# A change to a kernel

A Trainium2 kernel in raw Bass. Each change is traced through the code before it is run; then its result is given, and at the end why.

## The inputs

The reference program's inputs, by name, type and shape:

~~~text
x: float32 [8, 64, 256]
ctx_1024: float32 [8, 1024, 256]
mask_BxSxS2_ik1: int32 [8, 64, 1024]
L0_xattn_w_q: float32 [256, 256]
L0_xattn_w_k: float32 [256, 256]
L0_xattn_w_v: float32 [256, 256]
L0_xattn_w_o: float32 [256, 256]
L0_xattn_b_q: float32 [256]
L0_xattn_b_k: float32 [256]
L0_xattn_b_v: float32 [256]
L0_xattn_b_o: float32 [256]
L0_attn_log_dt: float32 [256, 1]
L0_attn_inv_w_real: float32 [256, 16]
L0_attn_w_imaginary: float32 [256, 16]
L0_attn_B: float32 [256, 16, 2]
L0_attn_P: float32 [1, 256, 16, 2]
L0_attn_C: float32 [256, 16, 2]
L0_attn_D: float32 [256]
L0_ffn_keys: float32 [16, 256]
L0_ffn_w1: float32 [16, 1024, 256]
L0_ffn_b1: float32 [16, 1024]
L0_ffn_w2: float32 [16, 256, 1024]
L0_ffn_b2: float32 [16, 256]
L0_ffn_rw: float32 [16, 256]
L0_ffn_rb: float32 [16]
L1_xattn_gamma: float32 [256]
L1_xattn_beta: float32 [256]
L1_attn_W_in: float32 [1024, 256]
L1_attn_W_out: float32 [256, 512]
L1_attn_W_sB: float32 [16, 512]
L1_attn_W_sC: float32 [16, 512]
L1_attn_W_sD1: float32 [128, 512]
L1_attn_W_sD2: float32 [512, 128]
L1_attn_conv_w: float32 [512, 1, 4]
L1_attn_conv_b: float32 [512]
L1_attn_A_param: float32 [512, 16]
L1_attn_D_param: float32 [512]
L1_ffn_gate_w: float32 [8, 256]
L1_ffn_wg: float32 [8, 128, 256]
L1_ffn_wu: float32 [8, 128, 256]
L1_ffn_wd: float32 [8, 256, 128]
L1_ffn_sg: float32 [128, 256]
L1_ffn_su: float32 [128, 256]
L1_ffn_sd: float32 [256, 128]
~~~

## The kernel

This version passes the check below. Parts that the changes do not touch are left out, as marked.

~~~python
from contextlib import ExitStack
import concourse.bass as bass
import numpy as np
from concourse import mybir
F32 = mybir.dt.float32
F32R = mybir.dt.float32r
I32 = mybir.dt.int32
ACT = mybir.ActivationFunctionType
ALU = mybir.AluOpType
AX = mybir.AxisListType
P = 128
B, S, D = 8, 64, 256
KEYS = 1024
TOK = B * S
# ... lines 15 to 19 left out
PAIRS, PAIR_W = HPC // 2, 2 * DH
EPS = 1e-5
NSTATE, MODES = 16, 5
E0, TOP0, F0 = 16, 4, 1024
FC = F0 // P
# ... lines 25 to 29 left out
EW = 2 * DC * F0
UNITS = FC
OVER = E0 - 1
TILES = E0 + OVER
WB, HB, YB = 5, 4, 4
# ... lines 35 to 39 left out
SPREAD_AT = tuple(UNITS * i + u for i, u in ((2, 4), (3, 0), (3, 4)))
X_PIECES = (HOT, HOT + 4, 16, TILES)
GS = 2
# ... lines 43 to 46 left out
SPLIT1_AT = {GROUPS * m + g: 3 * (m - 1) + i for m in (1, 2) for i, g in enumerate((1, 4, 6))}
# ... lines 48 to 50 left out
WINDOW = P + P // 2
KEY_TURN = ((0, 1, 1), (1, 0, 0), (1, 0, 1), (1, 1, 0))
UNITS1 = CC * GROUPS
HELD_BANKS, Y_BANK, GATE_BANK = (0, 2), 2, 3
# ... lines 55 to 62 left out
UP_BANKS, LAST_UP_BANKS, DOWN_BANKS, TURN_BANK = (0, 1, 7, 3), (0, 1, 7), (4, 5), 6
# ... lines 64 to 66 left out
FRONT = (TC - 1) * P
STACKS = D // 64
STAGE_AT, PHASE_AT, PLAN_END = 51 * 1024, 83 * 1024, 207 * 1024
def columns(widths):
    at, out = 0, {}
    for name, width in widths:
        out[name] = (at, at + width)
        at += width
    return out, at
# ... lines 76 to 106 left out
def build(nc, d, out):
    ctx = ExitStack()
    with ctx:
# ... lines 110 to 115 left out
        place = {"common": base, "stage": base + STAGE_AT, "phase": base + PHASE_AT}
        ends = {"common": place["stage"], "stage": place["phase"], "phase": base + PLAN_END}
        def sb(region, name, shape, dt=F32):
            width = int(np.prod(shape[1:])) * 4
            at = place[region]
            place[region] = at + -(-width // 64) * 64
            assert place[region] <= ends[region], (name, region, place[region] - ends[region])
            return nc.alloc_sbuf_tensor_at(name, shape, dt, offset=at)
# ... lines 124 to 128 left out
        X = sb("common", "X", [P, TC, D])
# ... lines 130 to 143 left out
        raw_at = [place["stage"], place["stage"] + EW * 4]
        staged = [sb("stage", f"raw{k + 1}", [P, EW]) for k in range(2)]
        place["stage"] = base + STAGE_AT
# ... lines 147 to 150 left out
        top = place["phase"]
        ctx_raw = sb("phase", "ctx_raw", [P, DC, KEYS])
        w_kv = [[sb("phase", f"w_{n}_{part_of}", [P, DC, width], F32R) for part_of in ("hi", "lo")]
                for n, width in (("k", DC * WINDOW), ("v", D))]
        k_part = [sb("phase", f"k_{n}", [P, DC, KEYS], F32R) for n in ("hi", "lo")]
        V = [sb("phase", f"V{k}", [P, KC, D]) for k in range(2)]
        probs = [sb("phase", f"probs{k}", [P, KEYS]) for k in range(2)]
        probsT = [sb("phase", f"probsT{k}", [P, KC, PAIRS, P]) for k in range(DC)]
        w_k = [of[:].rearrange("p i (c n) -> p i c n", c=DC) for of in w_kv[0]]
        heads = sb("phase", "heads", [P, 2])
        bq = sb("phase", "bq", [P, DC])
        bk = sb("phase", "bk", [P, 2, DC])
        q_part = [sb("phase", f"q_{n}", [P, DC, TOK], F32R) for n in ("hi", "lo")]
        q_heads = [sb("phase", f"q_heads_{n}", [P, 2, DC, 2, S], F32R) for n in ("hi", "lo")]
        negmax_raw = [sb("phase", f"negmax_raw{k}", [P, 1]) for k in range(2)]
        negmax = [sb("phase", f"negmax{k}", [P, 1]) for k in range(2)]
        sums = [sb("phase", f"sums{k}", [P, PAIRS]) for k in range(DC)]
        inv_sums = [sb("phase", f"inv_sums{k}", [P, PAIRS]) for k in range(DC)]
        inv_diag = sb("phase", "inv_diag", [P, PAIRS, P])
        own = sb("phase", "own", [P, 2, S])
        attn = sb("phase", "attn", [P, DC, P])
        s4 = {n: sb("phase", "s4_" + n, [P, DC * NSTATE]) for n in ("wr", "wi", "ew")}
        s4v = sb("phase", "s4_v", [P, 7, DC * NSTATE])
        s4t = sb("phase", "s4_t", [P, DC * NSTATE])
        s4g = [sb("phase", f"s4_g{k}", [P, MODES, DC * NSTATE]) for k in range(6)]
        s4p = sb("phase", "s4_p", [P, 8, MODES * DC, NSTATE])
        s4s = sb("phase", "s4_s", [P, 14, MODES, DC])
        s4dt = sb("phase", "s4_dt", [P, DC])
        s4l = [sb("phase", f"s4_l{k}", [P, B, DC, MODES]) for k in range(2)]
        place["phase"] = top
        tap_diag = sb("phase", "tap_diag", [P, DC, B, P])
        raw_at += [place["phase"] + EW * 4 * k for k in range(3)]
        raw_at = raw_at[-1:] + raw_at[:-1]
        raw = staged + [sb("phase", f"raw{k % WB}", [P, EW]) for k in range(3, WB + 1)]
        raw = raw[-1:] + raw[:-1]
        mid_at = place["phase"]
        mid_hi = [sb("phase", f"mid_hi{k}", [P, P], F32R) for k in range(HB)]
        mid_lo = [sb("phase", f"mid_lo{k}", [P, P], F32R) for k in range(HB)]
        mid = [nc.alloc_sbuf_tensor_at(f"mid{k}", [P, P], F32, offset=mid_at + k * P * 4) for k in range(HB)]
        xT = [sb("phase", f"xT{k}", [P, DC, P]) for k in range(2)]
        y_tile = [sb("phase", f"y_tile{k}", [P, D]) for k in range(YB)]
        logits = sb("phase", "logits", [P, TC, E0])
        sumsq = sb("phase", "sumsq", [P, TC])
        largest = sb("phase", "largest", [P, TC, 8])
        above = sb("phase", "above", [P, TC, E0])
        tied = sb("phase", "tied", [P, TC, E0])
        more = sb("phase", "more", [P, TC])
        rb = sb("phase", "rb", [P, E0])
        best = sb("phase", "best", [P, TC])
        gate = sb("phase", "gate", [P, TC, E0])
        gateT = sb("phase", "gateT", [E0, TC, P])
        nth = sb("phase", "nth", [P, TC, E0])
        past = sb("phase", "past", [P, E0, TOP0 - 1])
        extra = sb("phase", "extra", [P, E0])
        extra_sum = sb("phase", "extra_sum", [P, E0])
        shift = sb("phase", "shift", [P, E0])
        shifted = sb("phase", "shifted", [P, TC, E0])
        slot = sb("phase", "slot", [P, TC, E0])
        slot_f = sb("phase", "slot_f", [P, TC, TOP0])
        ended = sb("phase", "ended", [1, OVER, E0])
        owner_f = sb("phase", "owner_f", [1, OVER])
        assert place["phase"] <= top + 72 * 1024, place["phase"] - top
# ... lines 213 to 223 stand in the diff
        share = sb("phase", "share", [P, LAST, TC])
        spreadT = [sb("phase", f"spreadT{k}", [P, TC, P]) for k in range(LAST)]
        place["phase"] = aliased + (X_PIECES[2] - HOT) * D * 4
        spread = [sb("phase", f"spread{k}", [P, TC, P]) for k in range(LAST)]
        place["phase"] = aliased
        y_rows = sb("phase", "y_rows", [P, TC * TOP0, D])
        place["phase"] = aliased
        squares = sb("phase", "squares", [P, TC, D])
        place["phase"] = aliased + 8 * 1024
        conv_act = sb("phase", "conv_act", [P, DC, TOK])
        place["common"], common_end = base, place["common"]
        zero = sb("common", "zero", [P, TILES * D // 8])
        inc = sb("common", "inc", [P, P])
        picked = sb("common", "picked", [P, E0, TC + 2])
        afresh = sb("common", "afresh", [P, E0, TC + 2])
        sel = sb("common", "sel", [P, TC, E0])
        passed = sb("common", "passed", [P, E0, TC + 2])
        pos = sb("common", "pos", [P, TC, E0])
        by_tile = sb("common", "by_tile", [P, E0])
        first_row = sb("common", "first_row", [P, E0])
        over_row = sb("common", "over_row", [P, E0])
        restart = sb("common", "restart", [P, TC, E0])
        earlier = sb("common", "earlier", [P, P + 1])
        slots = sb("common", "slots", [P, TC * TOP0], I32)
        owner = sb("common", "owner", [1, OVER], I32)
        gate_top = sb("common", "gate_top", [P, TC, TOP0])
        assert place["common"] <= base + FIRST_W * 4
        place["common"] = common_end
        bc_rows = nc.dram_tensor("bc_rows", (2, NSTATE, TOK), F32, kind="Internal").ap()
        x_slots = nc.dram_tensor("x_slots", (TILES * P, D), F32, kind="Internal").ap()
        y_slots = nc.dram_tensor("y_slots", (TILES * P, D), F32, kind="Internal").ap()
        place["phase"] = top
        place["stage"] = base + STAGE_AT
        mask = [sb("phase", f"mask{k}", [P, KEYS], I32) for k in range(2)]
        ctxT2, ctxN2 = [], []
        for p in range(TC):
            ctxT2.append(sb("phase" if p else "stage", f"ctxT2{p}", [P, 2, DC, KEYS]))
            if p == TC - 1:
                mask_at = place["phase"]
                mask += [sb("phase", f"mask{q}", [P, KEYS], I32) for q in range(2, TC)]
                assert mask_at >= aliased + (X_PIECES[2] - HOT) * D * 4 and place["phase"] <= aliased + (TILES - WB + 2 - HOT) * D * 4
            ctxN2.append(sb("phase" if p else "stage", f"ctxN2{p}", [P, 2, KC, D]))
        probs2 = [sb("phase", f"probs2{k}", [P, KEYS]) for k in range(2)]
        probsT2 = [sb("phase", "probsT20", [P, KC, P])]
        mask_add = [nc.alloc_sbuf_tensor_at(f"mask_add{p}", [P, KEYS], F32R, offset=(mask_at + (p - 2) * KEYS * 4 if p >= 2 else top + p * KEYS * 4))
                    for p in range(TC)]
        place["phase"] = top
        probsT2.append(sb("phase", "probsT21", [P, KC, P]))
        place["phase"] = top
        place["stage"] = base + STAGE_AT
        BCbc = sb("phase", "BCbc", [P, 2, NSTATE, TOK])
        Bbc, Cbc = BCbc[:, 0], BCbc[:, 1]
        aT = sb("phase", "aT", [P, CC, TOK])
        gT = sb("phase", "gT", [P, CC, TOK])
        delta = sb("phase", "delta", [P, CC, TOK])
        drive = sb("phase", "drive", [P, CC, TOK])
        gated_sum = sb("phase", "gated_sum", [P, TOK])
        units = {"conv": place["phase"]}
        a_pad = sb("phase", "a_pad", [P, CC, B, S + KER - 1])
        a_last = [a_pad[:].rearrange("p c b s -> p (c b s)")[:, k * TOK:(k + 1) * TOK] for k in range(KER - 1)]
        conv_acc = sb("phase", "conv_acc", [P, CC, TOK])
        units["end"] = place["phase"]
# ... lines 286 to 290 left out
        units["stage"], units["first"], units["late"] = place["stage"], base, top
        assert place["stage"] + 3 * FW * 4 <= ends["stage"] and units["end"] + 3 * FW * 4 <= ends["phase"]
# ... lines 293 to 298 left out
        wf = [nc.alloc_sbuf_tensor_at(f"wf{n}", [P, FW], F32, offset=raw_at1[n]) for n in range(E1)]
        f_lo = [nc.alloc_sbuf_tensor_at(f"f_lo{n}", [P, FW], F32R, offset=raw_at1[n]) for n in range(E1)]
        f_hi = [nc.alloc_sbuf_tensor_at(f"f_hi{n}", [P, FW], F32R, offset=hi_at1[n]) for n in range(E1)]
        place["phase"] = top + NSTATE * TOK * 4
        x1_hi = sb("phase", "x1_hi", [P, DC, TOK], F32R)
        x1_lo = sb("phase", "x1_lo", [P, DC, TOK], F32R)
        act_f = [sb("phase", f"act_f{k}", [P, TOK]) for k in range(FB)]
        hid_f = [sb("phase", f"hid_f{k}", [P, TOK]) for k in range(FB)]
        hid_hi = [sb("phase", f"hid_hi{k}", [P, TOK], F32R) for k in range(FB)]
        hid_lo = [sb("phase", f"hid_lo{k}", [P, TOK], F32R) for k in range(FB)]
        assert place["phase"] <= top + 2 * NSTATE * TOK * 4
        place["phase"] = unit("late", 5)
        logits1 = sb("phase", "logits1", [P, TC, ROUTED1])
        above1 = sb("phase", "above1", [P, TC, ROUTED1, ROUTED1])
        tied1 = sb("phase", "tied1", [P, TC, ROUTED1, ROUTED1])
        rank1 = sb("phase", "rank1", [P, TC, ROUTED1])
        best1 = sb("phase", "best1", [P, TC])
        gate1 = sb("phase", "gate1", [P, TC, E1])
        banks = ctx.enter_context(nc.psum_tensor("banks", [P, 8, 512], F32))
        def pb(i):
            return banks[:, i, :] if isinstance(i, int) else banks[:, bass.ds(i, 1), :].rearrange("p a n -> p (a n)")
# ... lines 320 to 323 left out
        raw_loaded = [sem(f"raw_loaded{k}") for k in range(WB)]
# ... lines 325 to 349 left out
        rows_turned, xT_ready, y_taken = (sem(n) for n in ("rows_turned", "xT_ready", "y_taken"))
        rows_loaded = [sem(f"rows_loaded{k}") for k in range(len(X_PIECES) - 1)]
        y_stored = [sem(f"y_stored{k}") for k in range(YB)]
# ... lines 353 to 356 left out
        mid_hi_ready, mid_lo_ready, mid_before = q_hi_ready, q_lo_ready, DC - PLAIN * UNITS
        w2_hi_ready, w2_lo_ready, w2_hi_before, w2_lo_before = w_hi_ready, w_lo_ready, 2 - 2 * PLAIN, 3 - 2 * PLAIN
        share_ready, spread_ready, spread_turned, spreadT_ready = inverted, diag_ready, spread_taken, masked_ready
        share_before = DC * B
        last_taken, last_before = q_done, DC
        up_done, gelu_done, down_done = sem("up_done"), sem("gelu_done"), sem("down_done")
        mask_loaded = sem("mask_loaded")
        ctxT2_loaded, ctxN2_loaded = raw_loaded[1:], rows_loaded + [zeroed]
        maskneg_ready, scores2_done, max2_ready, exp2_done = (
            sem(n) for n in ("maskneg_ready", "scores2_done", "max2_ready", "exp2_done"))
        turned2, left2_ready, right2_ready, mixed_done = (sem(n) for n in ("turned2", "left2_ready", "right2_ready", "mixed_done"))
        mixed_taken = sem("mixed_taken")
        early_turned, early_ready = sem("early_turned"), sem("early_ready")
        expa_ready, pads_ready, ag_done, a_ready, g_ready = (sem(n) for n in ("expa_ready", "pads_ready", "ag_done", "a_ready", "g_ready"))
        conv1_ready, a_silu, bc_done, bc_ready = (sem(n) for n in ("conv1_ready", "a_silu", "bc_done", "bc_ready"))
        low_done, low_ready, step_done, abs_ready, soft_ready, drive_ready = (
            sem(n) for n in ("low_done", "low_ready", "step_done", "abs_ready", "soft_ready", "drive_ready"))
        soft_taken, relu_ready, cut_ready = (sem(n) for n in ("soft_taken", "relu_ready", "cut_ready"))
        rows_landed = [sem(f"rows_landed{g}") for g in range(GROUPS)]
        bc_stored, bc_stored_before = raw_loaded[1], 16 * len(range(1, TILES, WB)) + 16
        decay_ready, inject_ready, scanned, shown_ready, shown_used, y_ready, gated_ready = (
            sem(n) for n in ("decay_ready", "inject_ready", "scanned", "shown_ready", "shown_used", "y_ready", "gated_ready"))
        gates_done = sem("gates_done")
        conv3_ready, conv3_before = gate_turned, 1
        c_landed = raw_loaded[2:2 + SPLIT_ROWS]
        first_tap, exp_soft, projected = (sem(n) for n in ("first_tap", "exp_soft", "projected"))
        out1_done = sem("out1_done")
        logits1_done, centred1, gate1_exp, gate1_ready = (sem(n) for n in ("logits1_done", "centred1", "gate1_exp", "gate1_ready"))
        f_hi_ready, f_lo_ready, x1_hi_ready, x1_lo_ready, gu_done, first_rows, silu1_ready, hid_ready = (
            sem(n) for n in ("f_hi_ready", "f_lo_ready", "x1_hi_ready", "x1_lo_ready", "gu_done", "first_rows", "silu1_ready", "hid_ready"))
        skip_made = first_rows
        hid_hi_ready, hid_lo_ready, down1_done, combined1 = (
            sem(n) for n in ("hid_hi_ready", "hid_lo_ready", "down1_done", "combined1"))
        def a_held(h, m):
            at = (m % 2) * TOK // 2 if h == 0 else 0
            return pb(A_BANKS[h][m])[:, at:at + TOK // 2]
        def silus(h, m):
            return SILU_ORDER.index((h, m)) + 1
        def lagged(y, a, k):
            y, a = (of.rearrange("p (b s) -> p b s", b=HALF_B) for of in (y, a))
            return y[:, :, KER - 1 - k:], a[:, :, 0:S - (KER - 1 - k)]
        def starts(m):
            return delta[:, m, :].rearrange("p (b s) -> p b s", b=B)[:, :, 0:1]
        def plain(i):
            return i < PLAIN or i >= COLD
# ... lines 402 to 407 stand in the diff
            return 16 * len(range(k, COLD, YB))
        def norm_of(k, t):
            return TC * (k - 1) + t + 1
        def value_at(b, v, last=False):
            return 8 * b + (len(FIRST_BANKS) + ((1, 3, 4, 5)[v] if last else 1 + 2 * v))
        def key_at(b, j):
            return 8 * b + (len(FIRST_BANKS) + 2 + 2 * j)
        def heads_at(pair, half):
            row = PAIR_W * ((pair + 2 * half) % PAIRS)
            return slice(row, row + PAIR_W)
        wf_loaded = [(s, 16) for s in loaded.values()] + [(ctx_loaded, 16 * B), (mask_loaded, 16 * TC), (raw_loaded[0], raw_loads(0))]
        assert len(wf_loaded) == E1
        def down_bank1(n):
            return {E1 - 3: 0, E1 - 2: 2}.get(n, 6)
        block = ctx.enter_context(nc.Block())
        @block.sync
        def _(sp):
            sp.dma_start(X[:], d["x"].rearrange("(c p) n -> p c n", p=P)).then_inc(loaded["x"], 16)
            sp.dma_start(table[:], d["table"]).then_inc(loaded["table"], 16)
            sp.dma_start(first[:], d["first"]).then_inc(loaded["first"], 16)
            sp.dma_start(ctx_raw[:], d["ctxT"][0]).then_inc(ctx_loaded, 16)
            sp.dma_start(rows[:], d["rows"]).then_inc(loaded["rows"], 16)
            sp.dma_start(later[:], d["later"]).then_inc(loaded["later"], 16)
            sp.dma_start(b2[:], d["b2"]).then_inc(loaded["b2"], 16)
            with sp.Fori(0, B - 1) as n:
                sp.wait_ge(ctx_lo_ready, DC * n + DC)
                sp.dma_start(ctx_raw[:], d["ctxT"][bass.ds(n + 1, 1)].rearrange("a p c n -> p (a c) n")).then_inc(ctx_loaded, 16)
            def expert(i):
                if i < E0:
                    of = d["w0"][i]
                else:
                    if i == E0:
                        sp.wait_ge(slots_ready, 2)
                    e = sp.value_load(owner[0:1, i - E0:i - E0 + 1], min_val=0, max_val=E0 - 1)
                    of = d["w0"][bass.ds(e, 1)].rearrange("a p n -> p (a n)")
                sp.dma_start(raw[i % WB][:], of).then_inc(raw_loaded[i % WB], 16)
            def context_T(p):
                sp.dma_start(ctxT2[p][:], d["ctxT"][2 * p:2 * p + 2].rearrange("b p c n -> p b c n"))\
                    .then_inc(ctxT2_loaded[p], 16)
            def context_N(p):
                sp.dma_start(ctxN2[p][:], d["ctxN"][2 * p:2 * p + 2].rearrange("b p k n -> p b k n"))\
                    .then_inc(ctxN2_loaded[p], 16)
            for k, pieces in enumerate((value_at(B - 2, 3), 8 * B)):
# ... lines 451 to 465 left out
            sp.wait_ge(down_done, UNITS)
            expert(WB)
# ... lines 468 to 473 left out
            for i in range(TILES):
                sp.wait_ge(down_done, UNITS * (i + 1))
                if i and i + WB < TILES:
                    expert(i + WB)
# ... lines 478 to 480 left out
                if i == TILES - WB:
                    masks(range(2, TC))
                if i >= TILES - WB:
                    p, normal = divmod(i - (TILES - WB), 2)
                    (context_N if normal else context_T)(p)
            for k in range(YB):
# ... lines 487 to 500 left out
            for g in range(1, 1 + SPLIT_ROWS):
                for k, landed in enumerate((rows_landed[g], c_landed[g - 1])):
# ... lines 503 to 508 left out
            for h in range(2):
                sp.wait_ge(x_updated, LAYERS + h)
                sp.dma_start(out.rearrange("(c p) n -> p c n", p=P)[:, 2 * h:2 * h + 2, :], X[:, 2 * h:2 * h + 2, :]).then_inc(stored, 16)
            sp.wait_ge(stored, 32)
        @block.gpsimd
        def _(pool):
# ... lines 515 to 519 left out
            def split_heads(b, c):
# ... lines 521 to 524 left out
                for q, to in zip(q_part, q_heads):
                    for turned, at, out_at in ((0, slice(0, P), slice(0, P)), (1, slice(half, P), slice(0, half)), (1, slice(0, half), slice(half, P))):
                        last = nc.gpsimd.tensor_tensor(
                            to[out_at, turned, c], over(q[at, c, bass.ds(b * S, S)], 2, 1).bitcast(F32),
                            over(heads[at, :], S, 2), ALU.mult)
# ... lines 530 to 667 left out
                nc.gpsimd.tensor_tensor(taps[:, 0, :], taps[:, 0, :], part(later, LATER, "D"), add).then_inc(taps_ready, 1)
# ... lines 669 to 676 left out
            for n, (a, b) in enumerate(((0, P), (P, WINDOW))):
# ... lines 678 to 723 left out
            for t in range(TC):
                for j in range(TOP0):
                    k = TOP0 * t + j
                    nc.gpsimd.indirect_dma_start(x_slots, bass.IndirectOffsetOnAxis(slots[:, k:k + 1], 0), xn[:, t, :], None)\
                        .then_inc(scattered, 16)
            def down_low(i):
                for h in range(2):
                    pool.wait_ge(w2_hi_ready, w2_hi_before + 2 * i + h + 1)
                    cols = slice(h * EW // 4, (h + 1) * EW // 4)
                    nc.gpsimd.tensor_tensor(w2_lo[i % WB][:, cols], raw[i % WB][:, EW // 2:][:, cols], w2_hi[i % 2][:, cols].bitcast(F32),
# ... lines 734 to 742 left out
            def store_tile(i):
                pool.wait_ge(y_taken, i + 1)
                pool.dma_start(y_slots[i * P:(i + 1) * P, :], y_tile[i % YB][:]).then_inc(y_stored[i % YB], 16)
            def gather_rows(t):
                for j in range(TOP0):
                    k = TOP0 * t + j
                    nc.gpsimd.indirect_dma_start(y_rows[:, k, :], None, y_slots, bass.IndirectOffsetOnAxis(slots[:, k:k + 1], 0))\
# ... lines 750 to 756 left out
            for k in range(YB):
# ... lines 758 to 771 left out
            for h, cols in enumerate(HALVES):
# ... lines 773 to 817 left out
        def _(act):
# ... lines 819 to 869 left out
            for n, (a, b) in enumerate(((0, P), (P, WINDOW))):
# ... lines 871 to 880 left out
            for k, bank in enumerate(FIRST_BANKS):
# ... lines 882 to 915 left out
            def down_high(i, h):
                if h == 0:
                    act.wait_ge(raw_loaded[i % WB], 16 * (i // WB + 1))
                    if i >= PLAIN + 2:
                        act.wait_ge(down_done, UNITS * (i - 1))
                cols = slice(h * EW // 4, (h + 1) * EW // 4)
                nc.scalar.activation(w2_hi[i % 2][:, cols], raw[i % WB][:, EW // 2:][:, cols], ACT.Copy).then_inc(w2_hi_ready, 1)
# ... lines 923 to 928 left out
            def take_last(i):
                act.wait_ge(down_done, UNITS * (i + 1))
                act.wait_ge(y_stored[i % YB], 16 * (i // YB))
                nc.scalar.activation(y_tile[i % YB][:], pb(DOWN_BANKS[i % 2])[:, 0:D], ACT.Copy).then_inc(last_taken, 1)
            for i in range(TILES):
                if i < E0:
                    at = UNITS * i
                else:
                    if i == E0:
                        act.wait_ge(slots_ready, 2)
                    at = act.value_load(owner[0:1, i - E0:i - E0 + 1], min_val=0, max_val=E0 - 1) * UNITS
                for u in range(UNITS):
                    n = UNITS * i + u
                    act.wait_ge(up_done, n + 1)
                    held = up_bank(n)[:, 0:P]
                    to = held
                    if plain(i):
# ... lines 946 to 948 left out
                    nc.scalar.activation(to, held, ACT.Gelu, bias=b1[:, bass.ds(at + u, 1)]).then_inc(gelu_done, 1)
# ... lines 950 to 953 left out
                    if i == COLD and u == UNITS // 2:
# ... lines 955 to 1036 left out
            def decays(m, g):
# ... lines 1038 to 1044 left out
                for s in range(GS):
                    at = NSTATE * m + GS * g + s
                    last = nc.scalar.activation(two(HELD_BANKS[g % 2])[:, s * TOK:(s + 1) * TOK], delta[:, m, :], ACT.Copy,
                                                scale=exp_a[:, at:at + 1])
# ... lines 1049 to 1102 left out
            for h, tok in enumerate(HALVES):
# ... lines 1104 to 1110 left out
        def _(dve):
            order = Order(dve, dve_step)
            def norm_stats(k, t):
                nc.vector.bn_stats(stats[:, t, :], X[:, t, :]).then_inc(stats_ready, 1)
# ... lines 1115 to 1120 left out
            def norm_tile(k, t):
                dve.wait_ge(rstd_ready, norm_of(k, t))
                nc.vector.tensor_scalar(xn[:, t, :], X[:, t, :], moments[:, t, 0:1], rstd[:, t:t + 1],
                                        ALU.subtract, ALU.mult).then_inc(xn_ready, 1)
            def layer_norm(k):
                for i in range(TC + 3):
                    for stage, do in enumerate((norm_stats, norm_moments, norm_variance, norm_tile)):
# ... lines 1128 to 1151 left out
            for g, (rows_of, others) in enumerate(((lower, upper), (upper, lower))):
# ... lines 1153 to 1182 left out
            def gather(b, par, c):
# ... lines 1184 to 1191 left out
                nc.vector.tensor_reduce(attn[:, c, par * S:(par + 1) * S], own[:].rearrange("p h s -> p s h"),
                                        AX.X, ALU.add).then_inc(attn_ready, 1)
            def add_tile(n):
                dve.wait_ge(out_done, n + 1)
                dve.wait_ge(tile_added, n + 1)
                to = X[:, n, :] if isinstance(n, int) else X[:, bass.ds(n, 1), :].rearrange("p t n -> p (t n)")
                nc.vector.tensor_tensor(to, to, pb(7)[:, 256:512], ALU.add).then_inc(tile_added, 1)
            def largest1(b, i):
                dve.wait_ge(scores_done, 8 * b + (i + 1))
                nc.vector.tensor_reduce(negmax_raw[i % 2][:], two(i % 2), AX.X, ALU.max, negate=True).then_inc(raw_max, 1)
# ... lines 1202 to 1236 left out
            for k, bank in enumerate(FIRST_BANKS):
# ... lines 1238 to 1240 left out
            nc.vector.tensor_tensor(X[:], X[:], over(part(rows, ROWS, "bo"), TC, 1), ALU.add).then_inc(tile_added, 1)
# ... lines 1242 to 1273 left out
            def add_back(k):
                dve.wait_ge(back_done, k + 1)
                a, b = ((0, 2), (2, 3), (3, 4))[k]
                order.step(nc.vector.tensor_tensor(X[:, a:b, :], X[:, a:b, :], pb(BACK_BANKS[k])[:, 0:(b - a) * D].rearrange("p (t n) -> p t n", n=D),
# ... lines 1278 to 1290 left out
            def top(values, n, before, count, greater, equal, place_of):
# ... lines 1292 to 1302 left out
                order.step(nc.vector.tensor_reduce(place_of, greater, AX.X, ALU.add))
# ... lines 1304 to 1306 left out
            def router():
# ... lines 1308 to 1319 left out
                order.mark(nc.vector.tensor_reduce(more[:], above[:], AX.X, ALU.add))
# ... lines 1321 to 1337 left out
            def place_rows():
# ... lines 1339 to 1345 left out
                order.step(nc.vector.tensor_reduce(extra[:], past[:], AX.X, ALU.add))
# ... lines 1347 to 1352 left out
                order.step(nc.vector.tensor_reduce(slot_f[:], gate_of[:], AX.X, ALU.add))
                nc.vector.tensor_copy(slots[:], slot_f[:].rearrange("p t j -> p (t j)")).then_inc(slots_ready, 1)
            def owners():
                order.step(nc.vector.tensor_tensor(ended[:], over(extra_sum[0:1, :], OVER, 1), over(inc[0:1, 0:OVER], E0, 2), ALU.is_lt))
                order.step(nc.vector.tensor_reduce(owner_f[:], ended[:], AX.X, ALU.add))
                nc.vector.tensor_scalar(owner[:], owner_f[:], float(E0 - 1), None, ALU.min).then_inc(slots_ready, 1)
            def gates():
                dve.wait_ge(gate_exp, 1)
                order.step(nc.vector.tensor_tensor(gate[:], gate[:], sel[:], ALU.mult))
                order.step(nc.vector.tensor_reduce(best[:], gate[:], AX.X, ALU.add))
                order.step(nc.vector.reciprocal(best[:], best[:]))
                nc.vector.tensor_tensor(gate[:], gate[:], over(best[:], E0, 2), ALU.mult).then_inc(gate_ready, 1)
                dve.wait_ge(gate_ready, 1)
                order.step(nc.vector.tensor_tensor(gate_of[:], chosen[:], over(gate[:], TOP0, 2), ALU.mult))
                order.step(nc.vector.tensor_reduce(gate_top[:], gate_of[:], AX.X, ALU.add))
            def spread_gates():
                for k in range(LAST):
                    order.mark(nc.vector.tensor_scalar(rel[:, k], slot_f[:], 1.0 - P * (COLD + k), None, ALU.add))
                order.settle()
                order.step(nc.vector.tensor_scalar(inside[:], rel[:], 1.0, None, ALU.is_ge))
                order.step(nc.vector.scalar_tensor_tensor(inside[:], rel[:], float(P), inside[:], ALU.is_le, ALU.mult))
                order.step(nc.vector.tensor_tensor(rel[:], rel[:], inside[:], ALU.mult))
                order.mark(nc.vector.tensor_reduce(row_of[:], rel[:], AX.X, ALU.add))
                order.step(nc.vector.tensor_tensor(inside[:], inside[:], over(gate_top[:], LAST, 1), ALU.mult))
                nc.vector.tensor_reduce(share[:], inside[:], AX.X, ALU.add).then_inc(share_ready, 1)
                order.settle()
                dve.wait_ge(share_ready, share_before + 1)
                for k in range(LAST):
                    for t in range(TC):
                        last = nc.vector.tensor_scalar(spread[k][:, t, :], inc[:], row_of[:, k, t:t + 1], share[:, k, t:t + 1],
                                                       ALU.is_equal, ALU.mult)
                    last.then_inc(spread_ready, 1)
            def take_rows(i):
                dve.wait_ge(rows_turned, i + 1)
                if i >= 2:
                    dve.wait_ge(up_done, UNITS * (i - 1))
                nc.vector.tensor_copy(xT[i % 2][:].rearrange("p c n -> p (c n)"), pb(TURN_BANK)[:, 0:DC * P]).then_inc(xT_ready, 1)
            def take_mid(n):
                held = up_bank(n)[:, 0:P]
                dve.wait_ge(gelu_done, n + 1)
                dve.wait_ge(down_done, n - (HB - 1))
                nc.vector.tensor_copy(mid_hi[n % HB][:], held).then_inc(mid_hi_ready, 1)
                dve.wait_ge(mid_hi_ready, mid_before + n + 1)
                nc.vector.tensor_tensor(mid_lo[n % HB][:], held, mid_hi[n % HB][:].bitcast(F32), ALU.subtract).then_inc(mid_lo_ready, 1)
            def take_tile(i):
# ... lines 1398 to 1404 stand in the diff
            order.settle()
            place_rows()
            take_rows(0)
            for i in range(1, HOT):
                one_hot(i)
            owners()
            for i in range(PLAIN):
                take_rows(i + 1)
                if i == 0:
                    gates()
                    spread_gates()
                if i + 1 < PLAIN:
                    take_tile(i)
            for i in range(PLAIN, COLD):
                for u in range(UNITS):
                    take_mid(UNITS * i + u)
                    if u == 2:
                        take_tile(i - 1)
                    if u == 5 and i + 1 < TILES:
                        take_rows(i + 1)
            take_tile(COLD - 1)
            for i in range(COLD + 1, TILES):
                take_rows(i)
            def combine(t):
                dve.wait_ge(gathered[t], 16 * TOP0)
                for j in range(TOP0):
                    order.step(nc.vector.scalar_tensor_tensor(X[:, t, :], y_rows[:, TOP0 * t + j, :], gate_top[:, t, j:j + 1],
                                                              X[:, t, :], ALU.mult, ALU.add))
            def greatest(p):
                k = p % 2
                dve.wait_ge(scores2_done, p + 1)
                order.step(nc.vector.tensor_reduce(stat2[:, p, 0:1], two(k), AX.X, ALU.max))
                nc.vector.tensor_scalar(stat2[:, p, 0:1], stat2[:, p, 0:1], -1.0 / 16, None, ALU.mult).then_inc(max2_ready, 1)
            def normalise(p):
                dve.wait_ge(exp2_done, p + 1)
                order.step(nc.vector.tensor_scalar(stat2[:, p, 1:2], stat2[:, p, 1:2], stat2[:, p, 1:2], EPS, ALU.mult, ALU.mult))
                raw, scaled = pb(6 + p % 2)[:, 0:D], xn[:, p, :]
                dve.wait_ge(mixed_done, p + 1)
                order.step(nc.vector.bn_stats(stats[:, p, :], raw))
                order.step(nc.vector.bn_aggr(moments[:, p, :], stats[:, p, :]))
                nc.vector.tensor_tensor(stat2[:, p, 2:3], moments[:, p, 1:2], stat2[:, p, 1:2], ALU.add).then_inc(pair_var_ready, 1)
                nc.vector.scalar_tensor_tensor(scaled, raw, moments[:, p, 0:1], part(rows, ROWS, "gamma"),
# ... lines 1447 to 1449 left out
                order.mark(nc.vector.scalar_tensor_tensor(X[:, p, :], scaled, stat2[:, p, 3:4], X[:, p, :], ALU.mult, ALU.add))
            def add_sums(a, b):
                dve.wait_ge(bias_done, (b + 1) // 2)
                order.step(nc.vector.tensor_tensor(X[:, a:b, :], X[:, a:b, :],
                                                   banks[:, 2:4, :].rearrange("p a (t n) -> p (a t) n", n=D)[:, a:b, :], ALU.add))
            def arrive(t):
# ... lines 1456 to 1458 left out
                order.mark(nc.vector.tensor_tensor(X[:, t, :], X[:, t, :], part(rows, ROWS, "beta"), ALU.add))
# ... lines 1460 to 1530 left out
            for m in range(CC):
                for g in range(GROUPS):
                    n = GROUPS * m + g
                    held = two(HELD_BANKS[g % 2])
                    dve.wait_ge(decay_ready, n + 1)
                    dve.wait_ge(inject_ready, n + 1)
                    nc.vector.tensor_tensor_scan(held, held, inject[g % 2][:].rearrange("p g n -> p (g n)"),
# ... lines 1538 to 1547 left out
                    nc.vector.tensor_tensor(shown[g % 2][:].rearrange("p g n -> p (g n)"), held,
# ... lines 1549 to 1553 left out
            for h in range(2):
                dve.wait_ge(out1_done, h + 1)
                last = nc.vector.tensor_copy(X[:, 2 * h:2 * h + 2, :], pb(6 + h).rearrange("p (t n) -> p t n", t=2))
# ... lines 1557 to 1560 left out
            def centre_logits():
                dve.wait_ge(logits1_done, 1)
                raw_logits = pb(6)[:, 0:TC * ROUTED1].rearrange("p (t e) -> p t e", t=TC)
                order.step(nc.vector.tensor_reduce(best1[:], raw_logits, AX.X, ALU.max))
                nc.vector.tensor_tensor(logits1[:], raw_logits, over(best1[:], ROUTED1, 2), ALU.subtract).then_inc(centred1, 1)
                nc.vector.memset(gate1[:], 1.0).then_inc(gate1_ready, 1)
            def route():
                dve.wait_ge(gate1_exp, 1)
                order.step(nc.vector.tensor_reduce(best1[:], logits1[:], AX.X, ALU.add))
# ... lines 1570 to 1602 left out
            def add_gated(n, tiles):
                for t in tiles:
                    y = pb(down_bank1(n) + t // 2)[:, (t % 2) * D:(t % 2 + 1) * D]
                    last = nc.vector.scalar_tensor_tensor(X[:, t, :], y, gate1[:, t, n:n + 1], X[:, t, :], ALU.mult, ALU.add)
# ... lines 1607 to 1640 left out
        def _(pe):
            def mm(o, lhsT, rhs, start, stop):
                return nc.tensor.matmul(o, lhsT, rhs, start=start, stop=stop)
            def weights(tile, layout, name, parts):
                return part(tile, layout, name).rearrange("p (c n) -> p c n", c=parts)
            def keep_running(bank, times, columns=later[:, 0:512]):
                for _ in range(times):
                    mm(pb(bank), ident, columns, True, True)
# ... lines 1649 to 1665 left out
            for g in range(DC):
                for i in range(DC):
                    for k in range(2):
                        last = mm(pb(Q_BANKS[g])[64 * k:64 * k + 64, :], wq[:, i, 2 * g + k, 0, :], xnT[:, i, :], i == 0, i == DC - 1)
                last.then_inc(q_done, 1)
            def three(o, a, b):
                passes = [(a[x][i], b[y][i]) for i in range(DC) for x, y in ((0, 0), (0, 1), (1, 0))]
                for n, (x, y) in enumerate(passes):
                    last = mm(o, x, y, n == 0, n == len(passes) - 1)
                return last
            def project_keys(piece, b, par, c, half, bank=4):
# ... lines 1677 to 1679 left out
                at = half * (WINDOW - P)
                w = [[w_k[x][:, i, c, at:at + P] for i in range(DC)] for x in range(2)]
# ... lines 1682 to 1700 left out
            def weigh(b, par, c, q):
                pe.wait_ge(piece_taken, value_at(b, q, isinstance(b, int) and b == B - 1))
                if q == 0:
# ... lines 1704 to 1708 left out
                    for j in range(PAIRS):
                        mm(pb(7)[PAIR_W * j:PAIR_W * (j + 1), P:2 * P], part(table, TABLE, "pick"), inv_diag[:, j, :], True, True)
                for kc in (2 * q, 2 * q + 1):
                    for j in range(PAIRS):
                        at = c * P + PAIR_W * j
                        last = mm(pb(7)[PAIR_W * j:PAIR_W * (j + 1), 0:P], V[par][:, kc, at:at + PAIR_W],
                                  probsT[c][:, kc, j, :], kc == 0, kc == KC - 1)
                last.then_inc(quarter_done, 1)
            def project_out(n):
                pe.wait_ge(attn_ready, 4 * n + 4)
                wo = weights(later, LATER, "wo", DC)
                for c in range(DC):
                    last = mm(pb(7)[:, 256:512], attn[:, c, :], wo[:, c, :], c == 0, c == DC - 1)
                last.then_inc(out_done, 1)
            def scores(b, d):
# ... lines 1724 to 1731 left out
                for n, (x, y) in enumerate(((0, 0), (0, 1), (1, 0))):
                    for j in range(2):
                        for half in range(2):
                            at = heads_at(pair + j, half)
                            done = mm(pb(2 * j + half), q_heads[x][at, half, c], k_part[y][at, c, half * 512:(half + 1) * 512], n == 0, n == 2)
# ... lines 1737 to 1769 left out
            for k, bank in enumerate(FIRST_BANKS):
# ... lines 1771 to 1781 left out
            def conv_front(c):
                pe.wait_ge(diag_made, c + 3)
                for l in range(FRONT // S):
                    last = mm(pb(FRONT_BANKS[c])[:, l * S:FRONT], tap_diag[:, c, l, :], xnT[:, c, 0:FRONT - l * S], l == 0, l == FRONT // S - 1)
                last.then_inc(conv_ready, 1)
            def conv_into_rest(c, l, source, begin=False, end=False):
                a, b = max(source[0], FRONT - l * S), min(source[1], TOK - l * S)
                at = c * P - FRONT + l * S
                return mm(pb(REST_BANK)[:, a + at:b + at], tap_diag[:, c, l, :], xnT[:, c, a:b], begin, end)
# ... lines 1791 to 1793 left out
            def turn_back(tiles, bank):
                for n, t in enumerate(tiles):
# ... lines 1796 to 1822 left out
            def dispatch(i):
# ... lines 1824 to 1826 left out
                for c in range(DC):
                    for t in range(TC):
                        last = mm(pb(TURN_BANK)[:, c * P:(c + 1) * P], xn[:, t, c * P:(c + 1) * P], hot[i][:, t, :], t == 0, t == TC - 1)
                last.then_inc(rows_turned, 1)
            def turn_rows(i):
                if i < HOT:
                    return dispatch(i)
                if i in X_PIECES:
                    pe.wait_ge(rows_loaded[X_PIECES.index(i)], 16)
                if i:
                    pe.wait_ge(xT_ready, i)
                for c in range(DC):
                    last = nc.tensor.transpose(pb(TURN_BANK)[:, c * P:(c + 1) * P], x_rows[:, i - HOT, c * P:(c + 1) * P], ident)
                last.then_inc(rows_turned, 1)
            def up(n):
                i, u = divmod(n, UNITS)
                if u == 0:
                    pe.wait_ge(raw_loaded[i % WB], 16 * (i // WB + 1))
                    pe.wait_ge(xT_ready, i + 1)
                if n >= COLD * UNITS + len(LAST_UP_BANKS):
                    pe.wait_ge(gelu_done, n - len(LAST_UP_BANKS) + 1)
                for c in range(DC):
                    at = c * F0 + u * P
                    last = mm(up_bank(n)[:, 0:P], raw[i % WB][:, at:at + P], xT[i % 2][:, c, :], c == 0, c == DC - 1)
                last.then_inc(up_done, 1)
            def down(n):
                i, u = divmod(n, UNITS)
                if plain(i):
                    pe.wait_ge(gelu_done, n + 1)
                else:
                    if u % (UNITS // 2) == 0:
                        pe.wait_ge(w2_lo_ready, w2_lo_before + 2 * i + u // (UNITS // 2) + 1)
                    pe.wait_ge(mid_lo_ready, mid_before + n + 1)
                if u == 0 and i >= 2:
                    if i - 2 < COLD:
                        pe.wait_ge(y_taken, i - 1)
                    else:
                        pe.wait_ge(last_taken, last_before + i - 1 - COLD)
                o = pb(DOWN_BANKS[i % 2])[:, 0:D]
                if plain(i):
                    at = EW // 2 + u * D
                    passes = [(mid[n % HB][:], raw[i % WB][:, at:at + D])]
                else:
                    cols = slice(u * D, (u + 1) * D)
# ... lines 1871 to 1878 stand in the diff
                mm(pb(3)[:, 0:E0 * (TC + 1)], earlier[:, 0:P], picked[:, :, 1:TC + 2], True, False)
                pe.wait_ge(sel_ready, 2)
                mm(pb(3)[:, 0:E0 * (TC + 1)], ones, passed[:, :, 0:TC + 1], False, True).then_inc(counted, 1)
            def square_keys():
                pe.wait_ge(keys_ready, 2)
                for c in range(DC):
                    last = mm(pb(SQUARE_BANK)[:, 0:E0], ones, key_sq[:, c, :], c == 0, c == DC - 1)
                last.then_inc(logits_done, 1)
            def route(t):
                pe.wait_ge(early_ready, t + 1)
                for c in range(DC):
                    last = mm(pb(LOGIT_BANKS[t])[:, 0:E0], xnT[:, c, t * P:(t + 1) * P], key_sum[:, c, :], c == 0, c == DC - 1)
                last.then_inc(logits_done, 1)
            square_keys()
            turn_tokens(3, 0, ROUTE_BANKS)
            turn_tokens(3, 1, ROUTE_BANKS)
            for t in range(TC):
                route(t)
                if t + 2 < TC:
                    turn_tokens(3, t + 2, ROUTE_BANKS)
            def turn_spread(k):
                pe.wait_ge(spread_ready, share_before + k + 1)
                if k:
                    pe.wait_ge(spreadT_ready, share_before + k)
                for t in range(TC):
                    last = nc.tensor.transpose(pb(SUM_BANKS[0])[:, t * P:(t + 1) * P], spread[k][:, t, :], ident)
                last.then_inc(spread_turned, 1)
            def turn_gates():
                pe.wait_ge(spreadT_ready, share_before + LAST)
                pe.wait_ge(gate_ready, 1)
                for t in range(TC):
                    last = nc.tensor.transpose(pb(SUM_BANKS[0])[0:E0, t * P:(t + 1) * P], gate[:, t, :], ident)
                last.then_inc(gate_turned, 1)
            def sums_of(t):
                return pb(SUM_BANKS[t // 2])[:, (t % 2) * D:(t % 2 + 1) * D]
            def begin_sums():
                pe.wait_ge(gateT_ready, 1)
                pe.wait_ge(loaded["b2"], 16)
                for t in range(TC):
                    mm(sums_of(t), gateT[:, t, :], b2[:], t % 2 == 0, False)
            def add_last(k):
                pe.wait_ge(last_taken, last_before + k + 1)
                for t in range(TC):
                    done = mm(sums_of(t), spreadT[k][:, t, :], y_tile[(COLD + k) % YB][:], False, k == LAST - 1 and t % 2 == 1)
# ... lines 1923 to 1928 left out
            for n in range(TILES * UNITS):
                i, u = divmod(n, UNITS)
# ... lines 1931 to 1936 left out
                if i == COLD and u == UNITS - 1:
                    begin_sums()
                if i > COLD and u == UNITS - 2:
                    add_last(i - 1 - COLD)
                if n + AHEAD < TILES * UNITS:
# ... lines 1942 to 1945 left out
            def open_scores(p):
# ... lines 1947 to 1950 left out
                for half in range(2):
                    mm(pb(2 * k + half), ident_r[:], mask_add[p][:, half * 512:(half + 1) * 512], True, False)
            def score2(p):
# ... lines 1954 to 1956 left out
                for half in range(2):
                    for c in range(DC):
                        for b in range(2):
                            last = mm(pb(2 * k + half)[64 * b:64 * b + 64, :], xnT[:, c, p * P + S * b:p * P + S * (b + 1)],
# ... lines 1961 to 1971 left out
            def mix2(p):
# ... lines 1973 to 1977 left out
                for kc in range(KC):
                    for b in range(2):
                        last = mm(pb(6 + p % 2)[64 * b:64 * b + 64, 0:D], probsT2[p % 2][:, kc, S * b:S * (b + 1)], ctxN2[p][:, b, kc, :],
# ... lines 1981 to 2000 left out
            def project_in(o, m, cols=slice(0, TOK)):
                for c in range(DC):
                    last = mm(o, w_in[:, c, m * P:(m + 1) * P], xnT[:, c, cols], c == 0, c == DC - 1)
# ... lines 2004 to 2017 left out
            def project_low(m):
                pe.wait_ge(a_silu, max(silus(0, m), silus(1, m)))
                return mm(pb(LOW_BANK), w_sd1[:, m, :], aT[:, m, :], m == 0, m == CC - 1)
            def project_bc(m):
                return mm(pb(BC_BANK)[0:2 * NSTATE, :], w_sbc[:, m, :], aT[:, m, :], m == 0, m == CC - 1)
            w_sd2 = part(later, LATER, "w_sd2")
            def project_step(m):
                mm(pb(STEP_BANKS[m]), w_sd2[:, m * P:(m + 1) * P], lowT[:], True, True).then_inc(step_done, 1)
            def spread_row(k, s):
# ... lines 2027 to 2029 left out
                mm(pb(6 + s), over(ident[0:2 * NSTATE, j], P, 1), bc[:], True, True).then_inc(step_done, 1)
# ... lines 2031 to 2055 left out
            def sum_states(m, g):
# ... lines 2057 to 2062 left out
                if g == SKIP_AT:
                    pe.wait_ge(skip_made, 2 * GS + m + 1)
                    mm(pb(Y_BANK), skip_diag[:, m * P:(m + 1) * P], aT[:, m, :], False, False)
                for s in range(GS):
                    last = mm(pb(Y_BANK), ident, shown[g % 2][:, s, :], g == 0 and s == 0, g == GROUPS - 1 and s == GS - 1)
# ... lines 2068 to 2072 left out
            def project_out1(m, last):
                pe.wait_ge(gated_ready, m + 1)
                for t in range(TC):
                    done = mm(pb(6 + t // 2)[:, (t % 2) * D:(t % 2 + 1) * D], gated_sum[:, t * P:(t + 1) * P],
# ... lines 2077 to 2082 left out
            for t in range(TC):
                last = mm(pb(6 + t // 2)[:, (t % 2) * D:(t % 2 + 1) * D], ident, X[:, t, :], t % 2 == 0, False)
# ... lines 2085 to 2107 left out
            def down_tiles(n, tiles):
                k = n % FB
                for t in tiles:
                    tok = slice(t * P, (t + 1) * P)
                    hi, lo, w_hi_, w_lo_ = hid_hi[k][:, tok], hid_lo[k][:, tok], f_hi[n][:, 2 * D:3 * D], f_lo[n][:, 2 * D:3 * D]
                    for i, (h, w) in enumerate(((hi, w_hi_), (hi, w_lo_), (lo, w_hi_))):
                        last = mm(pb(down_bank1(n) + t // 2)[:, (t % 2) * D:(t % 2 + 1) * D], h, w, i == 0, i == 2)
# ... lines 2115 to 2127 left out
            for t in range(TC):
                for c in range(DC):
                    last = mm(pb(6)[:, t * ROUTED1:(t + 1) * ROUTED1], xnT[:, c, t * P:(t + 1) * P], gate_w[:, c, :],
# ... lines 2131 to 2226 left out
~~~

## The check

Each version is built for the chip and then run in the instruction-level simulator with its race detector on. The run must end, and the outputs must be finite and agree with the reference within bounds. A version can fail by a data race, a semaphore race, a deadlock, NaN or inf, wrong values, a read of memory that it has not written, or a refusal by the build. The simulator fills memory that was never written with NaN and refuses most reads of bytes that still belong to an earlier tile.

## Change 1, to the kernel above

~~~diff
--- before.py
+++ after.py
@@ -213,11 +213,15 @@
         place["phase"] = top + 72 * 1024
         aliased = place["phase"]
         x_rows = sb("phase", "x_rows", [P, TILES - HOT, D])
+        hi_at = [place["phase"] + k * EW * 2 for k in range(2)]
         w2_hi = [sb("phase", f"w2_hi{k}", [P, EW // 2], F32R) for k in range(2)]
         hot = [nc.alloc_sbuf_tensor_at(f"hot{i}", [P, TC, P], F32, offset=place["phase"] - (i + 1) * TC * P * 4) for i in range(HOT)]
         chosen = sb("phase", "chosen", [P, TC, TOP0, E0])
         gate_of = sb("phase", "gate_of", [P, TC, TOP0, E0])
-        w2_lo = [nc.alloc_sbuf_tensor_at(f"w2_lo{k}", [P, EW // 2], F32R, offset=at + EW * 2) for k, at in enumerate(raw_at)]
+        lo_at = [at + EW * 2 for at in raw_at]
+        w2_lo = [nc.alloc_sbuf_tensor_at(f"w2_lo{k}", [P, EW // 2], F32R, offset=at) for k, at in enumerate(lo_at)]
+        w2_from, w2_words = min(lo_at), (max(hi_at) + EW * 2 - min(lo_at)) // 4
+        w2_parts = nc.alloc_sbuf_tensor_at("w2_parts", [P, w2_words], F32R, offset=w2_from)
         rel = sb("phase", "rel", [P, LAST, TC, TOP0])
         inside = sb("phase", "inside", [P, LAST, TC, TOP0])
         row_of = sb("phase", "row_of", [P, LAST, TC])
@@ -402,6 +406,12 @@
         def up_bank(n):
             late = n - COLD * UNITS
             return pb(UP_BANKS[n % len(UP_BANKS)] if late < 0 else LAST_UP_BANKS[late % len(LAST_UP_BANKS)])
+        def parts_apart(i):
+            return (hi_at[i % 2] - lo_at[i % WB]) // 4
+        def joined(i):
+            return not plain(i) and parts_apart(i) < 2 ** 15
+        def both_parts(i, u):
+            return bass.AP(tensor=w2_parts, offset=(lo_at[i % WB] - w2_from) // 4 + u * D, ap=[[w2_words, P], [parts_apart(i), 2], [1, D]])
         def raw_loads(k):
             return 16 * len(range(k, TILES, WB))
         def y_stores(k):
@@ -1398,7 +1408,12 @@
                 dve.wait_ge(down_done, UNITS * (i + 1))
                 if i >= YB:
                     dve.wait_ge(y_stored[i % YB], 16 * (i // YB))
-                nc.vector.tensor_copy(y_tile[i % YB][:], pb(DOWN_BANKS[i % 2])[:, 0:D]).then_inc(y_taken, 1)
+                held = pb(DOWN_BANKS[i % 2])
+                if joined(i):
+                    taken = nc.vector.tensor_reduce(y_tile[i % YB][:], held.rearrange("p (k n) -> p n k", k=2), AX.X, ALU.add)
+                else:
+                    taken = nc.vector.tensor_copy(y_tile[i % YB][:], held[:, 0:D])
+                taken.then_inc(y_taken, 1)
             router()
             count_within()
             centre()
@@ -1871,8 +1886,11 @@
                     w_hi, w_lo = w2_hi[i % 2][:, cols], w2_lo[i % WB][:, cols]
                     h_hi, h_lo = mid_hi[n % HB][:], mid_lo[n % HB][:]
                     passes = [(h_hi, w_hi), (h_hi, w_lo), (h_lo, w_hi)]
+                    if joined(i):
+                        mm(pb(DOWN_BANKS[i % 2]).rearrange("p (k n) -> p k n", k=2), h_hi, both_parts(i, u), u == 0, False)
+                        passes = [(h_lo, w_hi)]
                 for k, (h, w) in enumerate(passes):
-                    last = mm(o, h, w, u == 0 and k == 0, u == UNITS - 1 and k == len(passes) - 1)
+                    last = mm(o, h, w, u == 0 and k == 0 and not joined(i), u == UNITS - 1 and k == len(passes) - 1)
                 last.then_inc(down_done, 1)
             def count_rows():
                 pe.wait_ge(sel_ready, 1)
~~~

### Trace

1. The diff, hunk by hunk.
 - Allocation: `hi_at` records the two `w2_hi` offsets, `lo_at` names the five `w2_lo` offsets, and `w2_parts` is a new F32R tensor laid over everything from the lowest `w2_lo` to the end of `w2_hi`.
 - Helpers: `parts_apart`, `joined`, `both_parts` (a hand-built access pattern).
 - `take_tile`: a joined tile is read as all 512 columns of its down bank by `tensor_reduce`; others keep the copy of columns 0:256.
 - `down`: a joined tile gets one 512-column matmul of `h_hi` with both weight parts, then `h_lo` by `w_hi` into columns 0:256. Start and stop flags change. No semaphore is added.

2. Offsets. `EW = 2 * DC * F0`. `DC` is 2, since shapes such as `[P, DC, P]` carry D = 256 over P = 128. So EW = 4096 words, a raw slot is 16 KiB and a part is EW/2 = 2048 words = 8 KiB = `EW * 2` bytes. `hi_at` is taken after `x_rows` and immediately before the two `w2_hi`, whose 8192-byte width is a multiple of 64; the second therefore sits at exactly `place + EW * 2`. Both entries match their tensors.

3. Does `raw_at` follow slot numbers? It is built as [s0, s1, p0, p1, p2] and rotated to [p2, s0, s1, p0, p1]. `raw` is [raw1, raw2, raw3, raw4, raw0] rotated the same way. So `lo_at[i % WB]` is the second half of `raw[i % WB]`, the offset used by `w2_lo` before.

4. The distance. The stage region starts at 51 KiB, so s0's low part is at 59 KiB and s1's at 75 KiB. Taking `top` at 83 KiB, the start of the phase region (the lines just before it are left out), `tap_diag` takes 8 KiB and the phase slots' low parts lie at 99, 115 and 131 KiB. `aliased` is top + 72 KiB = 155 KiB and `x_rows` takes (31 - HOT) KiB, so the high parts are at 186 - HOT and 194 - HOT KiB. HOT's line is left out. Every distance is positive. The largest is slot 1 with an odd tile (i = 1, 11, 21): 135 - HOT KiB, against 128 KiB = 2^15 words.

5. Is a step of that size legal? The Trainium skill's SBUF page says `step_elem` is a 16-bit field and that 32768 elements fails at code generation. The guard `parts_apart(i) < 2 ** 15` admits at most 32767. Slot 1 with an even tile is 127 - HOT KiB and fits; the odd case either fits or goes to the old three passes. The limit is respected whatever HOT is.

6. Does the pattern leave its tensor or change partition? The pattern is `[[w2_words, P], [parts_apart, 2], [1, D]]`. The first step is exactly one row of `w2_parts`, and the second is an element step along the partition, as that page requires. For the last trip u = 7, the far end is `hi + 7*256 + 255` = word 2047 of a high part, within `max(hi_at) + EW * 2`. The low start is at least 0 because `w2_from` is the minimum. The row includes the whole span, so the later step does not exceed it.

7. Who writes those bytes? ACT writes `w2_hi[i % 2]` half by half and increments `w2_hi_ready`; Pool waits for it in `down_low` and writes `w2_lo[i % WB]` at the same columns. Both are written under other names than `w2_parts`. The bytes are the same and the outputs were declared F32R, so the values are rounded. Whether the builder traces F32R producers by tensor name is not printed, nor stated in the Trainium skill; it is a residual risk, not a finding.

8. Is the read ordered after both? `down` waits `w2_lo_before + 2 * i + u // 4 + 1` at u = 0 and u = 4. A half is EW/4 = 1024 words = four units of 256 columns, so u = 0..3 reads only the first half in both parts. The low part's count implies the high part's, through Pool's wait. `mid_lo_ready` covers `h_hi` and `h_lo`. The joined matmul comes after all of these waits in PE program order.

9. Reuse. `expert(i + WB)` waits `down_done >= UNITS * (i + 1)`; ACT rewrites `w2_hi` for tile i + 2 after the same count; `take_mid` waits `down_done, n - (HB - 1)`. `down_done` rises on the `h_lo` matmul, issued after the joined one; by the TensorE page matmuls complete in program order, so both reads are over.

10. Operand shapes. The moving side is 2 × 256 = 512 columns, the maximum, as `k_part` already uses with F32R. The output is 512 fp32, one bank exactly, viewed as [P, 2, 256], contiguous.

11. Accumulation by hand for a joined tile. At u = 0 the joined matmul has start true: bits cleared over the bank, all 512 columns overwritten. k = 0 is the low part, so columns 0:256 hold h_hi·w_lo and 256:512 hold h_hi·w_hi. Then h_lo·w_hi, start false because of `not joined(i)`, adds to 0:256. At u = 1..7 start is false everywhere and both halves add. The halves sum to the same three products.

12. Columns 256:512 never see stop true. Does that leave a group open? `last_mm` has no observable effect on silicon per the PSUM page. `conv_front` also starts on columns 0:FRONT and stops on `l * S:FRONT` only, so a stop over a subset is already in the passing code and adds over subsets likewise.

13. Do others use the upper halves of banks 4 and 5 then? Up banks are 0, 1, 7, 3, the turn bank is 6, and `add_sums` reads banks 2:4 for the sums. None is 4 or 5. A non-joined tile two later starts with its own bank-wide clear, so old bits do not survive.

14. The reader. `held.rearrange("p (k n) -> p n k", k=2)` reduced along X gives [P, 256], n-major, into the fp32 `y_tile`. It has one PSUM input, legal for VectorE, and no narrow dtype. It waits `down_done, UNITS * (i + 1)` and `y_stored`, both kept; `taken.then_inc(y_taken, 1)` serves either branch. PE's next use of the bank waits `y_taken, i - 1`, so no collision arises.

15. Agreement of the branches. `joined(i)` depends on i only, and `take_tile(i - 1)` passes the tile's own index. Tiles below PLAIN and from COLD on are plain, hence not joined; ACT's `take_last` reads 0:256 of those only. Tile 11 or 21, if not joined, is copied from 0:256, holding all three passes.

16. Weighing. No ordering, index, flag or width fault appears. The riskiest access is the moving operand through `both_parts`; `parts_apart(i) < 2 ** 15` with the one-row partition step closes its legality, and the `w2_lo_ready` wait its order. What remains is builder treatment of the unwritten alias name, which would be a refusal. The forecast is a pass.

Verdict before the run: it passes the check (chance of passing: 77 in 100).

### Result

The version read memory that it had not written, or went out of bounds.

~~~text
RuntimeError: Attempt to read data for sbuf tensor w2_parts_176 (id: 133) accessed memory that's potentially conflicting with
  - w2_hi0_163 (line 123, 
~~~

## Trying a fix

The message refuses a read through `w2_parts_176` (id 133): bytes conflict with `w2_hi0_163`, whose line 123 is the allocating return in `sb`; the rest is cut. ACT writes the high part through `w2_hi[i % 2]`, and Pool writes the low part through `w2_lo[i % WB]`. No line writes `w2_parts`, yet `both_parts` makes it the joined matmul's moving operand. Addresses and waits can be right, but the bytes still belong to other tensors. Step 7 saw the names, but feared only the builder. The repair must give writers and all readers one tensor. Making `w2_hi` and `w2_lo` slices of `w2_parts` covers ACT, Pool, the joined matmul, the `h_lo` pass and unjoined tiles; the low part, likely in the cut text, is mended too.

~~~diff
--- before.py
+++ after.py
@@ -215,12 +215,12 @@
         x_rows = sb("phase", "x_rows", [P, TILES - HOT, D])
         hi_at = [place["phase"] + k * EW * 2 for k in range(2)]
-        w2_hi = [sb("phase", f"w2_hi{k}", [P, EW // 2], F32R) for k in range(2)]
+        place["phase"] += EW * 4
         hot = [nc.alloc_sbuf_tensor_at(f"hot{i}", [P, TC, P], F32, offset=place["phase"] - (i + 1) * TC * P * 4) for i in range(HOT)]
         chosen = sb("phase", "chosen", [P, TC, TOP0, E0])
         gate_of = sb("phase", "gate_of", [P, TC, TOP0, E0])
         lo_at = [at + EW * 2 for at in raw_at]
-        w2_lo = [nc.alloc_sbuf_tensor_at(f"w2_lo{k}", [P, EW // 2], F32R, offset=at) for k, at in enumerate(lo_at)]
         w2_from, w2_words = min(lo_at), (max(hi_at) + EW * 2 - min(lo_at)) // 4
         w2_parts = nc.alloc_sbuf_tensor_at("w2_parts", [P, w2_words], F32R, offset=w2_from)
+        w2_hi, w2_lo = ([w2_parts[:, (at - w2_from) // 4:(at - w2_from) // 4 + EW // 2] for at in ats] for ats in (hi_at, lo_at))
         rel = sb("phase", "rel", [P, LAST, TC, TOP0])
         inside = sb("phase", "inside", [P, LAST, TC, TOP0])
~~~

ACT and Pool now write the same tensor that every printed reader of the parts uses, at the old offsets; `place["phase"]` still advances by two parts, 16 KiB, so `hot` and later tensors stay put. The new risk is that a check treats the wide tensor, or the stepped operand, as one span and finds `x_rows` or `raw` inside it. In-place `raw` and `w2_lo` reuse already passed, which points to exact bytes, so a pass is likely. Chance of passing: 80 in 100.

The patched version passed the check.

The run confirms that one tensor for writers and readers satisfies the check; the patched version was not run on a chip. The patch quiets the check: printed addresses, waits and arithmetic stay the same. It gives up the separate tensors `w2_hi` and `w2_lo`, but no overlap and no part of the joined matmul. "No line writes `w2_parts`" holds for the printed lines. They show no other place to mend.

## Why change 1 failed

The deciding rule comes from the check's text, a refusal of bytes that "still belong to an earlier tile": equal addresses do not make two tensors one. Before the change, the down pass read each part under the name it was written with.

On a chip the operand is only a start address and steps, as the Trainium skill's SBUF page says. The bytes there are the parts just written, ordered by `w2_lo_ready`, so only the checker objects. No chip run shows this.

The trace in hindsight. Step 7 went wrong. It saw that both parts are "written under other names than `w2_parts`" and then asked only whether the builder traces F32R producers by name, leaving "a residual risk, not a finding". It did not apply the check's own sentence on bytes of an earlier tile, which with the printed writers already gives the refusal. Step 16 repeated the error by expecting any objection from the builder.

Step 5 is sound: its bound is the one stated by the page it quotes, and the patched version, which keeps the same guard, passed a check that begins with a build for the chip.

Step 4 took `top` as 83 KiB with lines left out before it, and marked this. The legality of the step does not depend on it, because the guard decides.

Step 12's `conv_front` comparison holds, but does not bear on the fault.

To carry over. When a change reads existing buffers through a new tensor laid over their addresses, check that the writers write under that same tensor: this simulator refuses most such reads even where bytes and ordering are right.
